# Two RWKV-6 layers: time mixing with per-head state scan, channel mixing

A Trainium2 kernel in raw Bass, and a series of changes to it. Each change is traced through the code, then its result is given.

The kernel runs two layers over four batches of 512 tokens by 512 channels, with one hand-written instruction stream per engine and nested `Fori` loops over layers and batches. PE fills four rotating PSUM banks `work` in the order of `JOBS`, and ACT or DVE empties each bank before PE reuses it, as the `full` and `LEFT` flags require. For each of four channel chunks, SP spreads rows of `vt` into a three-slot `ring`, DVE scans the state in 16 groups of four columns per batch, and PE reduces the results into `py`, which ACT and DVE normalise, scale and gate. `Flag.wait` turns a per-batch count into an absolute threshold `it * self.per + (n + self.primed)`. The residual goes through `xres` and `out`, and weights are loaded once per layer.

## The inputs

The reference program's inputs, by name, type and shape:

~~~text
x: float32 [4, 512, 512]
ctx_2048: float32 [4, 512, 512]
L0_xattn_ln1_w: float32 [512]
L0_xattn_ln1_b: float32 [512]
L0_xattn_ln2_w: float32 [512]
L0_xattn_ln2_b: float32 [512]
L0_xattn_maa_x: float32 [512]
L0_xattn_maa_w1: float32 [512, 160]
L0_xattn_maa_w2: float32 [5, 32, 512]
L0_xattn_maa_stack: float32 [5, 512]
L0_xattn_time_decay: float32 [512]
L0_xattn_decay_w1: float32 [512, 64]
L0_xattn_decay_w2: float32 [64, 512]
L0_xattn_faaaa: float32 [32, 16]
L0_xattn_Wr: float32 [512, 512]
L0_xattn_Wk: float32 [512, 512]
L0_xattn_Wv: float32 [512, 512]
L0_xattn_Wg: float32 [512, 512]
L0_xattn_Wo: float32 [512, 512]
L0_xattn_gn_w: float32 [512]
L0_xattn_gn_b: float32 [512]
L0_xattn_ffn_maa_k: float32 [512]
L0_xattn_ffn_maa_r: float32 [512]
L0_xattn_ffn_Wk: float32 [512, 512]
L0_xattn_ffn_Wr: float32 [512, 512]
L0_xattn_ffn_Wv: float32 [512, 512]
L1_xattn_ln1_w: float32 [512]
L1_xattn_ln1_b: float32 [512]
L1_xattn_ln2_w: float32 [512]
L1_xattn_ln2_b: float32 [512]
L1_xattn_maa_x: float32 [512]
L1_xattn_maa_w: float32 [512]
L1_xattn_maa_k: float32 [512]
L1_xattn_maa_v: float32 [512]
L1_xattn_maa_r: float32 [512]
L1_xattn_maa_g: float32 [512]
L1_xattn_maa_w1: float32 [512, 160]
L1_xattn_maa_w2: float32 [5, 32, 512]
L1_xattn_time_decay: float32 [512]
L1_xattn_decay_w1: float32 [512, 64]
L1_xattn_decay_w2: float32 [64, 512]
L1_xattn_faaaa: float32 [32, 16, 1]
L1_xattn_Wr: float32 [512, 512]
L1_xattn_Wk: float32 [512, 512]
L1_xattn_Wv: float32 [512, 512]
L1_xattn_Wg: float32 [512, 512]
L1_xattn_Wo: float32 [512, 512]
L1_xattn_gn_w: float32 [512]
L1_xattn_gn_b: float32 [512]
L1_xattn_fmaa_k: float32 [512]
L1_xattn_fmaa_r: float32 [512]
L1_xattn_fWk: float32 [512, 512]
L1_xattn_fWr: float32 [512, 512]
L1_xattn_fWv: float32 [512, 512]
~~~

## The kernel

This version passes the check below.

~~~python
import numpy as np
import concourse.bass as bass
from concourse import mybir
from contextlib import ExitStack
F32 = mybir.dt.float32
ALU = mybir.AluOpType
ACT = mybir.ActivationFunctionType
P = 128
LAYERS, B, T, C = 2, 4, 512, 512
H, S = 32, 16
CT, TT = C // P, T // P
DM, DD, NF = 32, 64, 5
EPS = 1e-5
VG = 4
GROUPS = S // VG
SLOTS = 3
NGROUP = CT * GROUPS
BW, BK, BR, BV, BG = range(NF)
LN1W, LN1B, MAAX, MAAW, MAAK, MAAR, MAAV, MAAG, TDECAY, UBONUS = range(10)
NVA = 10
MAA = {BW: MAAW, BK: MAAK, BR: MAAR, BV: MAAV, BG: MAAG}
GNW, GNB, LN2W, LN2B, FMK, FMR = range(6)
NVF = 6
WK, WR, WV, WG = range(4)
WO, FK, FR, FV = range(4)
IDENT, HMEAN, CENTRE, HONES, REDUCE = 0, 1, 2, 3, 4
NCONST = REDUCE + S
WORK = 4
JOBS = []
JOBS += [("xa", c) for c in range(CT)]
JOBS += [("maa_hidden", 0), ("maa_hidden", 1)]
JOBS += [("mix", BW, c) for c in range(CT)] + [("mix", BK, c) for c in range(CT)]
JOBS += [("decay_hidden",)]
JOBS += [("mix", f, c) for f in (BR, BV, BG) for c in range(CT)]
for _c in range(CT + 1):
    if _c < CT:
        JOBS += [("w", _c), ("k", _c), ("r", _c), ("v", _c)]
    if _c > 0:
        JOBS += [("g", _c - 1)]
JOBS += [("wo", t) for t in range(TT)]
JOBS += [("xc", c) for c in range(CT)]
JOBS += [("fk", c) for c in range(CT)]
JOBS += [("fr", t) for t in range(TT)]
JOBS += [("fv", t) for t in range(TT)]
BANK = {job: i % WORK for i, job in enumerate(JOBS)}
TURN = {job: i // WORK for i, job in enumerate(JOBS)}
PER_BANK = [sum(BANK[j] == b for j in JOBS) for b in range(WORK)]
MIX_ORDER = [(f, c) for f in (BW, BK, BR, BV, BG) for c in range(CT)]
class Flag:
    def __init__(self, sem, per, primed=0):
        self.sem, self.per, self.primed = sem, per, primed
    def wait(self, engine, it, n):
        engine.wait_ge(self.sem, it * self.per + (n + self.primed))
def build(nc, x, weights_a, weights_f, maa_w1, maa_w2, decay_w1, decay_w2, vectors_a, vectors_f, prev, s0, consts, out):
    ctx = ExitStack()
    with ctx:
        def sb(name, shape):
            return ctx.enter_context(nc.sbuf_tensor(name, shape, F32))
        def flag(name, per=1, primed=0):
            return Flag(ctx.enter_context(nc.semaphore(name)), per, primed)
        wa = sb("wa", [P, 4, CT, C])
        wf = sb("wf", [P, 4, CT, C])
        mw1 = sb("mw1", [P, CT, NF * DM])
        mw2 = sb("mw2", [P, 2, C])
        dw1 = sb("dw1", [P, CT, DD])
        dw2 = sb("dw2", [DD, C])
        va = sb("va", [P, NVA, CT])
        vf = sb("vf", [P, NVF, CT])
        bonus = sb("bonus", [P, CT, P])
        cst = sb("cst", [P, NCONST, P])
        pv = sb("pv", [P, B, 2, CT])
        st0 = sb("st0", [P, B, CT, S])
        xres = sb("xres", [P, TT, C])
        xa = sb("xa", [P, CT, T + 1])
        sx = sb("sx", [P, CT, T])
        mixed = sb("mixed", [P, 4, CT, T])
        hid = sb("hid", [P, T])
        hid4 = sb("hid4", [DM, T])
        dhid = sb("dhid", [DD, T])
        kt = sb("kt", [P, 2, T])
        rt = sb("rt", [P, 2, T])
        vt = sb("vt", [P, 2, T])
        wt = sb("wt", [P, 2, T])
        ring = sb("ring", [P, SLOTS, VG, T])
        states = sb("states", [P, VG, T])
        rk = sb("rk", [P, T])
        uv = sb("uv", [P, T])
        sq = sb("sq", [P, T])
        yn = sb("yn", [P, T])
        stats = sb("stats", [P, TT, 6])
        mv = sb("mv", [P, TT, 2])
        vareps = sb("vareps", [P, TT])
        power = sb("power", [P, TT])
        rstd = sb("rstd", [P, TT])
        eps = sb("eps", [P, 1])
        srow = sb("srow", [P, CT, S])
        xn = ring[:, 1]
        normed = mixed[:, 0]
        xxx = mixed[:, 1]
        SLOT = {BK: 0, BR: 1, BV: 2, BW: 3, BG: 3}
        gate = sx
        yg = xa
        sig = mixed[:, 3]
        xk2, xr2, kk, rr = (mixed[:, i] for i in range(4))
        scratch = [rk, uv]
        work = [ctx.enter_context(nc.psum_tensor(f"work{i}", [P, 512], F32)) for i in range(WORK)]
        py = [ctx.enter_context(nc.psum_tensor(f"py{i}", [P, 512], F32)) for i in range(2)]
        pbonus = ctx.enter_context(nc.psum_tensor("pbonus", [P, 512], F32))
        pvar = ctx.enter_context(nc.psum_tensor("pvar", [P, 512], F32))
        full = [flag(f"work_full{b}", PER_BANK[b]) for b in range(WORK)]
        consts_in = flag("consts_in")
        gates_passed = flag("gates_passed")
        power_ready = flag("power_ready")
        weights_a_in = flag("weights_a_in")
        weights_f_in = flag("weights_f_in")
        batch_done = flag("batch_done", TT, primed=1)
        bonus_ready = flag("bonus_ready")
        home = flag("home", 16)
        xn_in = flag("xn_in", 16)
        xres_in = flag("xres_in", 16)
        stats_done = flag("stats_done", 2 * TT)
        moments_done = flag("moments_done", 2 * TT)
        vareps_ready = flag("vareps_ready", 2)
        rstd_done = flag("rstd_done", 2)
        normed_ready = flag("normed_ready", 2 * TT)
        prev_ready = flag("prev_ready", 2)
        s0_ready = flag("s0_ready")
        xa_ready = flag("xa_ready", CT)
        sx_ready = flag("sx_ready", 2)
        xxx_ready = flag("xxx_ready", CT)
        hid_ready = flag("hid_ready", 2)
        dhid_ready = flag("dhid_ready")
        mterm_done = flag("mterm_done", NF * CT)
        mix_ready = flag("mix_ready", NF * CT)
        exp_done = flag("exp_done", CT)
        w_ready = flag("w_ready", CT)
        k_ready = flag("k_ready", CT)
        r_ready = flag("r_ready", CT)
        v_ready = flag("v_ready", CT)
        rk_ready = flag("rk_ready", CT)
        bonus_sum = flag("bonus_sum", CT)
        uv_ready = flag("uv_ready", CT)
        uses = [len(range(s, NGROUP, SLOTS)) for s in range(SLOTS)]
        vb_in = [flag(f"vb_in{s}", uses[s] * VG * 16) for s in range(SLOTS)]
        kv_done = flag("kv_done", NGROUP * 2)
        scan_done = flag("scan_done", NGROUP * VG)
        rs_ready = flag("rs_ready", NGROUP * 3)
        reduced = flag("reduced", NGROUP)
        sq_ready = flag("sq_ready", CT)
        var_ready = flag("var_ready", CT)
        yln_done = flag("yln_done", CT)
        ystd_done = flag("ystd_done", CT)
        yn_ready = flag("yn_ready", CT)
        affine_done = flag("affine_done", CT)
        gate_ready = flag("gate_ready", CT, primed=1)
        yz_done = flag("yz_done", CT)
        sig_ready = flag("sig_ready")
        yg_ready = flag("yg_ready", CT)
        xatt_ready = flag("xatt_ready", TT)
        xc_ready = flag("xc_ready", CT)
        xk2_ready = flag("xk2_ready", CT)
        xr2_ready = flag("xr2_ready", CT)
        relu_done = flag("relu_done", CT)
        kk_ready = flag("kk_ready", CT)
        rr_ready = flag("rr_ready", TT)
        gated_done = flag("gated_done", TT)
        LEFT = {}
        for c in range(CT):
            LEFT["xa", c] = xa_ready, c + 1
            LEFT["w", c] = exp_done, c + 1
            LEFT["k", c] = k_ready, c + 1
            LEFT["r", c] = r_ready, c + 1
            LEFT["v", c] = v_ready, c + 1
            LEFT["g", c] = gate_ready, c + 1
            LEFT["xc", c] = xc_ready, c + 1
            LEFT["fk", c] = relu_done, c + 1
        for t in range(TT):
            LEFT["wo", t] = xatt_ready, t + 1
            LEFT["fr", t] = rr_ready, t + 1
            LEFT["fv", t] = gated_done, t + 1
        for i in range(2):
            LEFT["maa_hidden", i] = hid_ready, i + 1
        for i, (f, c) in enumerate(MIX_ORDER):
            LEFT["mix", f, c] = mterm_done, i + 1
        LEFT["decay_hidden",] = dhid_ready, 1
        out_t = out.rearrange("b (i p) c -> b p i c", p=P)
        x_t = x.rearrange("b (i p) c -> b p i c", p=P)
        DMAS_A, DMAS_F = 5 + 4, 1 + 4
        def bank(job):
            return work[BANK[job]]
        def pass_gate(engine):
            engine.sem_inc(gates_passed.sem, 1)
        def take(engine, it, job):
            full[BANK[job]].wait(engine, it, TURN[job] + 1)
        def spread(c, v):
            rows = vt[:, c % 2]
            step = rows.ap[0][0]
            return bass.AP(rows.tensor, rows.offset + v * step, [[S * step, P // S], [0, S], [1, T]])
        block = ctx.enter_context(nc.Block())
        @block.sync
        def _(sp):
            for tile, src in ((cst, consts), (pv, prev), (st0, s0)):
                sp.dma_start(tile[:], src).then_inc(consts_in.sem, 16)
            with sp.Fori(0, LAYERS) as layer:
                gate_ready.wait(sp, layer * B, 0)
                pass_gate(sp)
                for tile, src in ((va, vectors_a), (mw1, maa_w1), (mw2, maa_w2), (dw1, decay_w1), (dw2, decay_w2)):
                    sp.dma_start(tile[:], src[bass.ds(layer, 1)][0]).then_inc(weights_a_in.sem, 16)
                for i in range(4):
                    sp.dma_start(wa[:, i], weights_a[bass.ds(layer, 1)][0, :, i]).then_inc(weights_a_in.sem, 16)
                batch_done.wait(sp, layer * B, 0)
                pass_gate(sp)
                sp.dma_start(vf[:], vectors_f[bass.ds(layer, 1)][0]).then_inc(weights_f_in.sem, 16)
                for i in range(4):
                    sp.dma_start(wf[:, i], weights_f[bass.ds(layer, 1)][0, :, i]).then_inc(weights_f_in.sem, 16)
                with sp.Fori(0, B) as b:
                    it = layer * B + b
                    for j in range(NGROUP):
                        c, q = j // GROUPS, j % GROUPS
                        if q == 0:
                            v_ready.wait(sp, it, c + 1)
                            pass_gate(sp)
                        if j >= SLOTS:
                            reduced.wait(sp, it, j - SLOTS + 1)
                        for i in range(VG):
                            sp.dma_start(ring[:, j % SLOTS, i], spread(c, VG * q + i)).then_inc(vb_in[j % SLOTS].sem, 16)
        @block.scalar
        def _(act):
            nc.scalar.nop().then_inc(gate_ready.sem, 1)
            act.dma_start(xn, x_t[0]).then_inc(xn_in.sem, 16)
            for b in range(B):
                act.dma_start(out[b], x[b]).then_inc(home.sem, 16)
            act.wait_ge(consts_in.sem, 3 * 16)
            act.wait_ge(power_ready.sem, 2)
            def leave(it, job, dst, func, done, **kw):
                take(act, it, job)
                nc.scalar.activation(dst, bank(job)[0:dst.shape[0], :], func, **kw).then_inc(done.sem, 1)
            def leave_w(it, c):
                leave(it, ("w", c), wt[:, c % 2], ACT.Exp, exp_done, bias=va[:, TDECAY, c:c + 1])
                exp_done.wait(act, it, c + 1)
                nc.scalar.activation(wt[:, c % 2], wt[:, c % 2], ACT.Exp, scale=-1.0).then_inc(w_ready.sem, 1)
            def leave_tile(it, name, c, dst, done):
                leave(it, (name, c), dst[:, c % 2], ACT.Identity, done)
            def square(it, c):
                reduced.wait(act, it, GROUPS * (c + 1))
                if c > 0:
                    var_ready.wait(act, it, c)
                nc.scalar.activation(sq[:], py[c % 2][:], ACT.Square).then_inc(sq_ready.sem, 1)
            def deviation(it, c):
                var_ready.wait(act, it, c + 1)
                if c > 0:
                    yz_done.wait(act, it, c)
                nc.scalar.activation(yn[:], pvar[:], ACT.Ln, bias=eps[:, 0:1]).then_inc(yln_done.sem, 1)
                yln_done.wait(act, it, c + 1)
                nc.scalar.activation(yn[:], yn[:], ACT.Exp, scale=-0.5).then_inc(ystd_done.sem, 1)
            def affine(it, c):
                yn_ready.wait(act, it, c + 1)
                nc.scalar.activation(yn[:], yn[:], ACT.Identity, scale=vf[:, GNW, c:c + 1],
                                     bias=vf[:, GNB, c:c + 1]).then_inc(affine_done.sem, 1)
            with act.Fori(0, LAYERS) as layer:
                act.wait_ge(weights_a_in.sem, layer * (16 * DMAS_A) + 16 * DMAS_A)
                act.wait_ge(weights_f_in.sem, layer * (16 * DMAS_F) + 16 * DMAS_F)
                with act.Fori(0, B) as b:
                    it = layer * B + b
                    nc.scalar.copy(srow[:], st0[:, bass.ds(b, 1)][:, 0]).then_inc(s0_ready.sem, 1)
                    nc.scalar.copy(xa[:, :, 0], pv[:, bass.ds(b, 1)][:, 0, 1]).then_inc(prev_ready.sem, 1)
                    for c in range(CT):
                        leave(it, ("xa", c), xa[:, c, 1:], ACT.Identity, xa_ready,
                              scale=va[:, LN1W, c:c + 1], bias=va[:, LN1B, c:c + 1])
                    leave(it, ("maa_hidden", 0), hid[:], ACT.Tanh, hid_ready)
                    leave(it, ("maa_hidden", 1), hid4[:], ACT.Tanh, hid_ready)
                    leave(it, ("decay_hidden",), dhid[:], ACT.Tanh, dhid_ready)
                    home.wait(act, it, 16 * B)
                    act.dma_start(xres[:], out_t[bass.ds(b, 1)][0]).then_inc(xres_in.sem, 16)
                    leave_w(it, 0)
                    leave_tile(it, "k", 0, kt, k_ready)
                    leave_tile(it, "r", 0, rt, r_ready)
                    leave_tile(it, "v", 0, vt, v_ready)
                    for c in range(CT):
                        if c > 0:
                            square(it, c - 1)
                        if c < CT - 1:
                            if c > 0:
                                rs_ready.wait(act, it, 3 * GROUPS * c)
                            leave_w(it, c + 1)
                            leave_tile(it, "k", c + 1, kt, k_ready)
                        else:
                            leave(it, ("g", c), gate[:, c], ACT.Identity, gate_ready)
                        if c > 0:
                            deviation(it, c - 1)
                        if c < CT - 1:
                            leave_tile(it, "r", c + 1, rt, r_ready)
                        if c > 0:
                            affine(it, c - 1)
                        if c < CT - 1:
                            leave_tile(it, "v", c + 1, vt, v_ready)
                            leave(it, ("g", c), gate[:, c], ACT.Identity, gate_ready)
                    gate_ready.wait(act, it, CT)
                    nc.scalar.activation(sig, gate[:], ACT.Sigmoid).then_inc(sig_ready.sem, 1)
                    square(it, CT - 1)
                    act.dma_start(xn, out_t[bass.ds((b + 1) % B, 1)][0]).then_inc(xn_in.sem, 16)
                    deviation(it, CT - 1)
                    affine(it, CT - 1)
                    take(act, it, ("xc", 0))
                    nc.scalar.copy(xa[:, :, 0], pv[:, bass.ds(b, 1)][:, 0, 0]).then_inc(prev_ready.sem, 1)
                    for c in range(CT):
                        leave(it, ("xc", c), xa[:, c, 1:], ACT.Identity, xc_ready,
                              scale=vf[:, LN2W, c:c + 1], bias=vf[:, LN2B, c:c + 1])
                    for c in range(CT):
                        leave(it, ("fk", c), kk[:, c], ACT.Relu, relu_done)
                        relu_done.wait(act, it, c + 1)
                        nc.scalar.activation(kk[:, c], kk[:, c], ACT.Square).then_inc(kk_ready.sem, 1)
                    for t in range(TT):
                        leave(it, ("fr", t), rr[:, t], ACT.Sigmoid, rr_ready)
                    batch_done.wait(act, it, TT)
                    act.dma_start(out_t[bass.ds(b, 1)][0], xres[:]).then_inc(home.sem, 16)
            act.wait_ge(home.sem, 16 * (B + LAYERS * B))
            act.wait_ge(xn_in.sem, 16 * (1 + LAYERS * B))
        @block.gpsimd
        def _(pool):
            nc.gpsimd.memset(power[:], -0.5).then_inc(power_ready.sem, 1)
            nc.gpsimd.memset(eps[:], EPS).then_inc(power_ready.sem, 1)
            pool.wait_ge(power_ready.sem, 2)
            with pool.Fori(0, 2 * LAYERS * B) as i:
                pool.wait_ge(vareps_ready.sem, i + 1)
                nc.gpsimd.tensor_tensor(rstd[:], vareps[:], power[:], ALU.pow).then_inc(rstd_done.sem, 1)
        @block.vector
        def _(dve):
            nc.vector.nop().then_inc(batch_done.sem, 1)
            dve.wait_ge(consts_in.sem, 3 * 16)
            def normalise(it, half, src):
                n = half * TT
                for t in range(TT):
                    if half:
                        xatt_ready.wait(dve, it, t + 1)
                    nc.vector.bn_stats(stats[:, t], src[:, t]).then_inc(stats_done.sem, 1)
                stats_done.wait(dve, it, n + TT)
                pass_gate(dve)
                for t in range(TT):
                    nc.vector.bn_aggr(mv[:, t], stats[:, t]).then_inc(moments_done.sem, 1)
                moments_done.wait(dve, it, n + TT)
                nc.vector.tensor_scalar(vareps[:], mv[:, :, 1], EPS, None, ALU.add).then_inc(vareps_ready.sem, 1)
                rstd_done.wait(dve, it, half + 1)
                for t in range(TT):
                    nc.vector.tensor_scalar(normed[:, t], src[:, t], mv[:, t, 0:1], rstd[:, t:t + 1],
                                            ALU.subtract, ALU.mult).then_inc(normed_ready.sem, 1)
            def mix_add(it, i):
                f, c = MIX_ORDER[i]
                mterm_done.wait(dve, it, i + 1)
                nc.vector.tensor_tensor(mixed[:, SLOT[f], c], scratch[i % 2][:], xa[:, c, 1:],
                                        ALU.add).then_inc(mix_ready.sem, 1)
            def ynorm(it, c):
                ystd_done.wait(dve, it, c + 1)
                nc.vector.tensor_tensor(yn[:], py[c % 2][:], yn[:], ALU.mult).then_inc(yn_ready.sem, 1)
            def ygate(it, c):
                affine_done.wait(dve, it, c + 1)
                gate_ready.wait(dve, it, c + 1)
                nc.vector.tensor_tensor(yg[:, c, 1:], yn[:], gate[:, c], ALU.mult).then_inc(yz_done.sem, 1)
            def group(it, j):
                c, q = j // GROUPS, j % GROUPS
                s, h = j % SLOTS, c % 2
                vb_in[s].wait(dve, it, (j // SLOTS + 1) * VG * 16)
                for i in range(2):
                    part = ring[:, s, 2 * i:2 * i + 2]
                    nc.vector.tensor_tensor(part, part, kt[:, h:h + 1].broadcast_to([P, 2, T]),
                                            ALU.mult).then_inc(kv_done.sem, 1)
                if q == 0:
                    w_ready.wait(dve, it, c + 1)
                if j > 0:
                    rs_ready.wait(dve, it, 3 * j)
                for i in range(VG):
                    kv_done.wait(dve, it, 2 * j + i // 2 + 1)
                    nc.vector.tensor_tensor_scan(states[:, i], wt[:, h], ring[:, s, i],
                                                 srow[:, c, VG * q + i:VG * q + i + 1],
                                                 ALU.mult, ALU.add).then_inc(scan_done.sem, 1)
                for i in range(2):
                    scan_done.wait(dve, it, VG * j + 2 * i + 2)
                    nc.vector.tensor_tensor(ring[:, s, 2 * i:2 * i + 2, 1:], states[:, 2 * i:2 * i + 2, 0:T - 1],
                                            rt[:, h:h + 1, 1:].broadcast_to([P, 2, T - 1]),
                                            ALU.mult).then_inc(rs_ready.sem, 1)
                nc.vector.tensor_scalar(ring[:, s, :, 0], srow[:, c, VG * q:VG * q + VG], rt[:, h, 0:1], None,
                                        ALU.mult).then_inc(rs_ready.sem, 1)
            with dve.Fori(0, LAYERS) as layer:
                dve.wait_ge(weights_a_in.sem, layer * (16 * DMAS_A) + 16 * DMAS_A)
                dve.wait_ge(weights_f_in.sem, layer * (16 * DMAS_F) + 16 * DMAS_F)
                for c in range(CT):
                    nc.vector.tensor_scalar(bonus[:, c], cst[:, HONES], va[:, UBONUS, c:c + 1], None,
                                            ALU.mult).then_inc(bonus_ready.sem, 1)
                with dve.Fori(0, B) as b:
                    it = layer * B + b
                    xn_in.wait(dve, it, 16)
                    normalise(it, 0, xn)
                    prev_ready.wait(dve, it, 1)
                    xa_ready.wait(dve, it, CT)
                    nc.vector.tensor_tensor(sx[:], xa[:, :, 0:T], xa[:, :, 1:], ALU.subtract).then_inc(sx_ready.sem, 1)
                    sx_ready.wait(dve, it, 1)
                    for c in range(CT):
                        nc.vector.scalar_tensor_tensor(xxx[:, c], sx[:, c], va[:, MAAX, c:c + 1], xa[:, c, 1:],
                                                       ALU.mult, ALU.add).then_inc(xxx_ready.sem, 1)
                    for i, (f, c) in enumerate(MIX_ORDER):
                        take(dve, it, ("mix", f, c))
                        if i >= 2:
                            mix_ready.wait(dve, it, i - 1)
                        if (f, c) == (BG, 0):
                            take(dve, it, ("decay_hidden",))
                        nc.vector.scalar_tensor_tensor(scratch[i % 2][:], bank(("mix", f, c))[:], va[:, MAA[f], c:c + 1],
                                                       sx[:, c], ALU.add, ALU.mult).then_inc(mterm_done.sem, 1)
                        if i > 0:
                            mix_add(it, i - 1)
                    mix_add(it, NF * CT - 1)
                    s0_ready.wait(dve, it, 1)
                    for c in range(CT):
                        k_ready.wait(dve, it, c + 1)
                        r_ready.wait(dve, it, c + 1)
                        v_ready.wait(dve, it, c + 1)
                        if c == 0:
                            mix_ready.wait(dve, it, NF * CT)
                        nc.vector.tensor_tensor(rk[:], rt[:, c % 2], kt[:, c % 2], ALU.mult).then_inc(rk_ready.sem, 1)
                        group(it, GROUPS * c)
                        bonus_sum.wait(dve, it, c + 1)
                        if c > 0:
                            reduced.wait(dve, it, GROUPS * c)
                        nc.vector.tensor_tensor(uv[:], pbonus[:], vt[:, c % 2], ALU.mult).then_inc(uv_ready.sem, 1)
                        group(it, GROUPS * c + 1)
                        if c > 0:
                            ynorm(it, c - 1)
                        group(it, GROUPS * c + 2)
                        if c > 0:
                            ygate(it, c - 1)
                        group(it, GROUPS * c + 3)
                    sig_ready.wait(dve, it, 1)
                    for c in range(CT - 1):
                        yz_done.wait(dve, it, c + 1)
                        nc.vector.tensor_tensor(yg[:, c, 1:], yg[:, c, 1:], sig[:, c], ALU.mult).then_inc(yg_ready.sem, 1)
                    ynorm(it, CT - 1)
                    ygate(it, CT - 1)
                    yz_done.wait(dve, it, CT)
                    nc.vector.tensor_tensor(yg[:, CT - 1, 1:], yg[:, CT - 1, 1:], sig[:, CT - 1],
                                            ALU.mult).then_inc(yg_ready.sem, 1)
                    xres_in.wait(dve, it, 16)
                    for t in range(TT):
                        take(dve, it, ("wo", t))
                        nc.vector.tensor_tensor(xres[:, t], bank(("wo", t))[:], xres[:, t], ALU.add).then_inc(xatt_ready.sem, 1)
                    normalise(it, 1, xres)
                    prev_ready.wait(dve, it, 2)
                    xc_ready.wait(dve, it, CT)
                    nc.vector.tensor_tensor(sx[:], xa[:, :, 0:T], xa[:, :, 1:], ALU.subtract).then_inc(sx_ready.sem, 1)
                    sx_ready.wait(dve, it, 2)
                    for dst, vector, ready in ((xk2, FMK, xk2_ready), (xr2, FMR, xr2_ready)):
                        for c in range(CT):
                            nc.vector.scalar_tensor_tensor(dst[:, c], sx[:, c], vf[:, vector, c:c + 1], xa[:, c, 1:],
                                                           ALU.mult, ALU.add).then_inc(ready.sem, 1)
                    for t in range(TT):
                        take(dve, it, ("fv", t))
                        rr_ready.wait(dve, it, t + 1)
                        if t >= 2:
                            batch_done.wait(dve, it, t - 1)
                        nc.vector.tensor_tensor(scratch[t % 2][:], bank(("fv", t))[:], rr[:, t], ALU.mult).then_inc(gated_done.sem, 1)
                        gated_done.wait(dve, it, t + 1)
                        nc.vector.tensor_tensor(xres[:, t], xres[:, t], scratch[t % 2][:], ALU.add).then_inc(batch_done.sem, 1)
        @block.tensor
        def _(pe):
            pe.wait_ge(consts_in.sem, 3 * 16)
            def enter(it, job):
                if TURN[job] > 0:
                    done, n = LEFT[JOBS[JOBS.index(job) - WORK]]
                    done.wait(pe, it, n)
            def filled(ins, job):
                ins.then_inc(full[BANK[job]].sem, 1)
            def project(it, job, weight, src, column, width=P):
                enter(it, job)
                for i in range(CT):
                    ins = nc.tensor.matmul(bank(job)[0:width, :], weight[:, i, column:column + width], src[:, i],
                                           start=i == 0, stop=i == CT - 1)
                filled(ins, job)
            def project_tokens(it, job, weight, src, t):
                enter(it, job)
                for i in range(CT):
                    ins = nc.tensor.matmul(bank(job)[:], src[:, i, P * t:P * (t + 1)], weight[:, i],
                                           start=i == 0, stop=i == CT - 1)
                filled(ins, job)
            def transposes(it, name, half):
                normed_ready.wait(pe, it, (half + 1) * TT)
                for c in range(CT):
                    enter(it, (name, c))
                    for t in range(TT):
                        ins = nc.tensor.transpose(bank((name, c))[:, P * t:P * (t + 1)], normed[:, t, P * c:P * (c + 1)],
                                                  cst[:, IDENT])
                    filled(ins, (name, c))
            def mixes(it, f):
                for c in range(CT):
                    job = ("mix", f, c)
                    enter(it, job)
                    lo = DM * f if f < 4 else 0
                    src = hid if f < 4 else hid4
                    filled(nc.tensor.matmul(bank(job)[:], mw2[lo:lo + DM, f // 4, P * c:P * (c + 1)], src[lo:lo + DM, :],
                                            start=True, stop=True), job)
            def project_w(it, c):
                dhid_ready.wait(pe, it, 1)
                enter(it, ("w", c))
                filled(nc.tensor.matmul(bank(("w", c))[:], dw2[:, P * c:P * (c + 1)], dhid[:], start=True, stop=True), ("w", c))
            def project_tile(it, name, which, f, c):
                mix_ready.wait(pe, it, (MIX_ORDER.index((f, CT - 1)) + 1))
                project(it, (name, c), wa[:, which], mixed[:, SLOT[f]], P * c)
            def reduce(it, j):
                c, q = j // GROUPS, j % GROUPS
                if q == 0 and c >= 2:
                    yn_ready.wait(pe, it, c - 1)
                rs_ready.wait(pe, it, 3 * (j + 1))
                for i in range(VG):
                    ins = nc.tensor.matmul(py[c % 2][:], cst[:, REDUCE + VG * q + i], ring[:, j % SLOTS, i],
                                           start=q == 0 and i == 0, stop=q == GROUPS - 1 and i == VG - 1)
                ins.then_inc(reduced.sem, 1)
            def variance(it, c):
                sq_ready.wait(pe, it, c + 1)
                if c > 0:
                    yln_done.wait(pe, it, c)
                nc.tensor.matmul(pvar[:], cst[:, HMEAN], sq[:], start=True, stop=True).then_inc(var_ready.sem, 1)
            with pe.Fori(0, LAYERS) as layer:
                pe.wait_ge(weights_a_in.sem, layer * (16 * DMAS_A) + 16 * DMAS_A)
                pe.wait_ge(weights_f_in.sem, layer * (16 * DMAS_F) + 16 * DMAS_F)
                pe.wait_ge(bonus_ready.sem, layer * CT + CT)
                pass_gate(pe)
                with pe.Fori(0, B) as b:
                    it = layer * B + b
                    transposes(it, "xa", 0)
                    xxx_ready.wait(pe, it, CT)
                    project(it, ("maa_hidden", 0), mw1, xxx, 0)
                    project(it, ("maa_hidden", 1), mw1, xxx, P, DM)
                    hid_ready.wait(pe, it, 2)
                    mixes(it, BW)
                    mixes(it, BK)
                    mix_ready.wait(pe, it, CT)
                    project(it, ("decay_hidden",), dw1, mixed[:, SLOT[BW]], 0, DD)
                    for f in (BR, BV, BG):
                        mixes(it, f)
                    project_w(it, 0)
                    project_tile(it, "k", WK, BK, 0)
                    project_tile(it, "r", WR, BR, 0)
                    project_tile(it, "v", WV, BV, 0)
                    for c in range(CT):
                        more = c < CT - 1
                        rk_ready.wait(pe, it, c + 1)
                        if c > 0:
                            uv_ready.wait(pe, it, c)
                        nc.tensor.matmul(pbonus[:], bonus[:, c], rk[:], start=True, stop=True).then_inc(bonus_sum.sem, 1)
                        reduce(it, GROUPS * c)
                        if c > 0:
                            variance(it, c - 1)
                        if more:
                            project_w(it, c + 1)
                            project_tile(it, "k", WK, BK, c + 1)
                        else:
                            project_tile(it, "g", WG, BG, c)
                        reduce(it, GROUPS * c + 1)
                        uv_ready.wait(pe, it, c + 1)
                        nc.tensor.matmul(py[c % 2][:], cst[:, CENTRE], uv[:], start=False, stop=False)
                        if more:
                            project_tile(it, "r", WR, BR, c + 1)
                        reduce(it, GROUPS * c + 2)
                        if more:
                            project_tile(it, "v", WV, BV, c + 1)
                        reduce(it, GROUPS * c + 3)
                        if more:
                            project_tile(it, "g", WG, BG, c)
                    variance(it, CT - 1)
                    yg_ready.wait(pe, it, CT)
                    for t in range(TT):
                        project_tokens(it, ("wo", t), wf[:, WO], yg[:, :, 1:], t)
                    transposes(it, "xc", 1)
                    xk2_ready.wait(pe, it, CT)
                    for c in range(CT):
                        project(it, ("fk", c), wf[:, FK], xk2, P * c)
                    xr2_ready.wait(pe, it, CT)
                    for t in range(TT):
                        project_tokens(it, ("fr", t), wf[:, FR], xr2, t)
                    kk_ready.wait(pe, it, CT)
                    for t in range(TT):
                        project_tokens(it, ("fv", t), wf[:, FV], kk, t)
def program(nc):
    shapes = {
        "x": [B, T, C], "weights_a": [LAYERS, P, 4, CT, C], "weights_f": [LAYERS, P, 4, CT, C],
        "maa_w1": [LAYERS, P, CT, NF * DM], "maa_w2": [LAYERS, P, 2, C], "decay_w1": [LAYERS, P, CT, DD],
        "decay_w2": [LAYERS, DD, C], "vectors_a": [LAYERS, P, NVA, CT], "vectors_f": [LAYERS, P, NVF, CT],
        "prev": [P, B, 2, CT], "s0": [P, B, CT, S], "consts": [P, NCONST, P],
    }
    args = {n: nc.dram_tensor(f"in_{n}", s, F32, kind="ExternalInput").ap() for n, s in shapes.items()}
    out = nc.dram_tensor("out", [B, T, C], F32, kind="ExternalOutput").ap()
    build(nc, *args.values(), out)
def constants():
    row = np.arange(P)
    same = (row[:, None] // S == row[None, :] // S).astype(np.float32)
    m = np.zeros((P, NCONST, P), np.float32)
    m[:, IDENT] = np.eye(P)
    m[:, HMEAN] = same / S
    m[:, CENTRE] = np.eye(P) - same / S
    m[:, HONES] = same
    for v in range(S):
        m[:, REDUCE + v] = same * ((row % S == v)[None, :] - 1.0 / S)
    return m
def kernel(**inputs):
    import concourse.bacc as bacc
    from concourse.bass_utils import run_bass_kernel_spmd
    a = {k: np.asarray(v) for k, v in inputs.items()}
    def both(names0, names1, lay):
        return np.ascontiguousarray(np.stack([lay([a["L0_xattn_" + n] if isinstance(n, str) else n for n in names0]),
                                              lay([a["L1_xattn_" + n] if isinstance(n, str) else n for n in names1])]))
    def rows(w):
        return w.reshape(CT, P, -1).transpose(1, 0, 2)
    def transposed(ws):
        return np.stack([rows(w.T) for w in ws], axis=1)
    def columns(vs):
        return np.stack([v.reshape(CT, P).T for v in vs], axis=1)
    order0, order1 = [1, 0, 3, 2, 4], [0, 1, 3, 2, 4]
    stack = a["L0_xattn_maa_stack"]
    def maa_in(names, order):
        w = a[names].reshape(C, NF, DM)[:, order].reshape(C, NF * DM)
        return rows(w)
    def maa_out(names, order):
        w = a[names][order]
        return np.stack([w[:4].reshape(4 * DM, C), np.concatenate([w[4]] * 4)], axis=1)
    ctx = a["ctx_2048"]
    feeds = {
        "x": a["x"],
        "weights_a": both(["Wk", "Wr", "Wv", "Wg"], ["Wk", "Wr", "Wv", "Wg"], transposed),
        "weights_f": both(["Wo", "ffn_Wk", "ffn_Wr", "ffn_Wv"], ["Wo", "fWk", "fWr", "fWv"], transposed),
        "maa_w1": np.stack([maa_in("L0_xattn_maa_w1", order0), maa_in("L1_xattn_maa_w1", order1)]),
        "maa_w2": np.stack([maa_out("L0_xattn_maa_w2", order0), maa_out("L1_xattn_maa_w2", order1)]),
        "decay_w1": both(["decay_w1"], ["decay_w1"], lambda w: rows(w[0])),
        "decay_w2": both(["decay_w2"], ["decay_w2"], lambda w: w[0]),
        "vectors_a": both(["ln1_w", "ln1_b", "maa_x", stack[1], stack[0], stack[3], stack[2], stack[4], "time_decay", "faaaa"],
                          ["ln1_w", "ln1_b", "maa_x", "maa_w", "maa_k", "maa_r", "maa_v", "maa_g", "time_decay", "faaaa"], columns),
        "vectors_f": both(["gn_w", "gn_b", "ln2_w", "ln2_b", "ffn_maa_k", "ffn_maa_r"],
                          ["gn_w", "gn_b", "ln2_w", "ln2_b", "fmaa_k", "fmaa_r"], columns),
        "prev": ctx[:, :2].reshape(B, 2, CT, P).transpose(3, 0, 1, 2),
        "s0": ctx[:, 2:2 + S].reshape(B, CT, P, S).transpose(2, 0, 1, 3),
        "consts": constants(),
    }
    feeds = {f"in_{n}": np.ascontiguousarray(v) for n, v in feeds.items()}
    nc = bacc.Bacc("TRN2", target_bir_lowering=False, num_devices=1)
    program(nc)
    result = run_bass_kernel_spmd(nc, [feeds], core_ids=[0])
    return result.results[0]["out"]
~~~

## The check

Each version is built for the chip and then run in the instruction-level simulator with its race detector on. The run must end, and the outputs must be finite and agree with the reference within bounds. A version can fail by a data race (a PSUM bank conflict among them), a semaphore race, a deadlock, NaN or inf, wrong values, a read of memory that it has not written, or a refusal by the build. The simulator fills memory that was never written with NaN and refuses most reads of bytes that still belong to an earlier tile.

## Change 1, to the kernel above

~~~diff
--- before.py
+++ after.py
@@ -514,13 +514,12 @@
             def variance(it, c):
                 sq_ready.wait(pe, it, c + 1)
                 if c > 0:
-                    yln_done.wait(pe, it, c)
+                    ystd_done.wait(pe, it, c)
                 nc.tensor.matmul(pvar[:], cst[:, HMEAN], sq[:], start=True, stop=True).then_inc(var_ready.sem, 1)
             with pe.Fori(0, LAYERS) as layer:
                 pe.wait_ge(weights_a_in.sem, layer * (16 * DMAS_A) + 16 * DMAS_A)
                 pe.wait_ge(weights_f_in.sem, layer * (16 * DMAS_F) + 16 * DMAS_F)
                 pe.wait_ge(bonus_ready.sem, layer * CT + CT)
-                pass_gate(pe)
                 with pe.Fori(0, B) as b:
                     it = layer * B + b
                     transposes(it, "xa", 0)
~~~

The change makes `variance` wait on `ystd_done` instead of `yln_done` for each `c > 0`, and removes the `pass_gate(pe)` that stood between the `bonus_ready` wait and the batch loop. Two things are to be checked: whether each read of `pvar` in `deviation` ends before `variance` overwrites it, with no cycle of waits, and whether PE's layer waits order `bonus`, `wa` and `wf` before its matmuls.

`deviation(it, c)` issues Ln from `pvar[:]` with `.then_inc(yln_done.sem, 1)`, holds ACT at `yln_done.wait(act, it, c + 1)`, and then issues the in-place Exp that adds to `ystd_done`. Both flags gain 4 per batch, so a count of c on `ystd_done` contains c finished reads of `pvar`. As to a circle, `variance(1)` and `variance(2)` stand in PE's passes 2 and 3, and `variance(3)` stands after the loop. Each awaits `deviation(c - 1)` in ACT's pass c. Up to that call, the pass needs `reduced`, bank fills and `var_ready` from PE's passes up to c, and `rs_ready` and `yz_done` from DVE's passes up to c - 1. All of these lie ahead of PE's new wait, so the waits form a chain.

`pass_gate` holds one statement, an add to `gates_passed.sem`, on which no engine waits. PE's three thresholds stay ahead of `pe.Fori(0, B)`: 9 DMAs × 16 = 144 per layer, 5 × 16 = 80 per layer, and 4 `bonus` writes per layer. The Trainium skill's page "DMA: Bandwidth & Descriptors" says the full 16 means the data has landed. The matmuls follow these waits in PE's stream, so `wa`, `wf` and `bonus` are complete when read.

Verdict: it passes the check.

Result: the version passed the check.

## Change 2, to the kernel above

~~~diff
--- before.py
+++ after.py
@@ -203,13 +203,11 @@
                 sp.dma_start(tile[:], src).then_inc(consts_in.sem, 16)
             with sp.Fori(0, LAYERS) as layer:
                 gate_ready.wait(sp, layer * B, 0)
-                pass_gate(sp)
                 for tile, src in ((va, vectors_a), (mw1, maa_w1), (mw2, maa_w2), (dw1, decay_w1), (dw2, decay_w2)):
                     sp.dma_start(tile[:], src[bass.ds(layer, 1)][0]).then_inc(weights_a_in.sem, 16)
                 for i in range(4):
                     sp.dma_start(wa[:, i], weights_a[bass.ds(layer, 1)][0, :, i]).then_inc(weights_a_in.sem, 16)
                 batch_done.wait(sp, layer * B, 0)
-                pass_gate(sp)
                 sp.dma_start(vf[:], vectors_f[bass.ds(layer, 1)][0]).then_inc(weights_f_in.sem, 16)
                 for i in range(4):
                     sp.dma_start(wf[:, i], weights_f[bass.ds(layer, 1)][0, :, i]).then_inc(weights_f_in.sem, 16)
@@ -219,7 +217,6 @@
                         c, q = j // GROUPS, j % GROUPS
                         if q == 0:
                             v_ready.wait(sp, it, c + 1)
-                            pass_gate(sp)
                         if j >= SLOTS:
                             reduced.wait(sp, it, j - SLOTS + 1)
                         for i in range(VG):
~~~

The change removes the three `pass_gate(sp)` calls in the sync block, after the waits on `gate_ready`, `batch_done` and `v_ready`. Two things are to be checked: whether the weight DMAs into `wa`, `wf` and their companions stay ordered after the previous layer's last reads, and whether the DMAs into `ring` stay ordered after both the write of `vt` and the `reduced` count that frees the slot.

`gate_ready.wait(sp, layer * B, 0)` asks for 1 in layer 0, which ACT's `nop` supplies, and for 4 × 4 + 1 = 17 in layer 1. The 17th add follows ACT's read of the bank of `("g", 3)` in batch 3, PE's last job on `wa`; PE's matmuls complete in order, and that job waited for all 20 `mix_ready` adds, which follow DVE's last reads of `va`; ACT's reads of `va` stand earlier in ACT's own stream. `batch_done.wait(sp, layer * B, 0)` likewise asks for 17, and its last add follows the last `fv` job on `wf`, which lies behind ACT's and DVE's last reads of `vf`. The Trainium skill's page "DMA: Bandwidth & Descriptors" places semaphore waits on the issuing sequencer, before dispatch. Both waits therefore hold back the weight DMAs behind them.

For `ring`, `v_ready.wait(sp, it, c + 1)` follows ACT's write of `vt[:, c % 2]`. At j = 4, 8 and 12 the `reduced` wait now comes directly after it, and both precede the four DMAs. `reduced` at j - 2 means that `reduce(j - 3)`, the last reader of slot j % 3, has finished. For j = 0 to 2, `v_ready` of chunk 0 lies behind PE's reduces of the previous batch and behind DVE's reads of `xn`, which is slot 1. The removed calls only added to `gates_passed.sem`, on which no engine waits.

Verdict: it passes the check.

Result: the version passed the check.

## Change 3, to the kernel above

~~~diff
--- before.py
+++ after.py
@@ -284,22 +284,16 @@
                                 rs_ready.wait(act, it, 3 * GROUPS * c)
                             leave_w(it, c + 1)
                             leave_tile(it, "k", c + 1, kt, k_ready)
-                        else:
-                            leave(it, ("g", c), gate[:, c], ACT.Identity, gate_ready)
-                        if c > 0:
-                            deviation(it, c - 1)
-                        if c < CT - 1:
-                            leave_tile(it, "r", c + 1, rt, r_ready)
                         if c > 0:
                             affine(it, c - 1)
                         if c < CT - 1:
+                            leave_tile(it, "r", c + 1, rt, r_ready)
                             leave_tile(it, "v", c + 1, vt, v_ready)
-                            leave(it, ("g", c), gate[:, c], ACT.Identity, gate_ready)
+                        leave(it, ("g", c), gate[:, c], ACT.Identity, gate_ready)
                     gate_ready.wait(act, it, CT)
                     nc.scalar.activation(sig, gate[:], ACT.Sigmoid).then_inc(sig_ready.sem, 1)
                     square(it, CT - 1)
                     act.dma_start(xn, out_t[bass.ds((b + 1) % B, 1)][0]).then_inc(xn_in.sem, 16)
-                    deviation(it, CT - 1)
                     affine(it, CT - 1)
                     take(act, it, ("xc", 0))
                     nc.scalar.copy(xa[:, :, 0], pv[:, bass.ds(b, 1)][:, 0, 0]).then_inc(prev_ready.sem, 1)
~~~

The change removes both calls of `deviation` from the scalar block and reorders the calls around them, with `affine` before the `r` tile and one shared `leave` for `g`. Two things are to be checked: whether `ystd_done` and `yln_done` reach the counts that `ynorm` and `variance` wait for, and whether the new order of `affine` and the bank leaves forms no cycle with PE and DVE.

The adds to `yln_done` and `ystd_done` stand in the body of `deviation`, and the diff takes out its two calls, `deviation(it, c - 1)` and `deviation(it, CT - 1)`. `ynorm(it, 0)` still holds DVE at `ystd_done.wait(dve, it, c + 1)`, which in the first batch asks for 0 × 4 + 1 = 1 against a count of 0. DVE arrives there in pass 1, after `group(it, 5)`, and stops. `variance(1)` would also want `yln_done` at 1, but it stands in PE's pass 2, which PE does not reach.

Six finished groups have put 6 × 3 = 18 on `rs_ready`. PE goes on through `reduce(5)` and the `r` projection for chunk 2, then `reduce(6)` asks for 3 × 7 = 21, which needs DVE's next group. ACT finishes `square(0)` and the `w` and `k` leaves of chunk 2, then `affine(it, 0)` waits for `yn_ready` at 1, which `ynorm(0)` would add. The move of `affine` ahead of the `r` leave makes no circle of its own, since `ynorm(0)` stands behind groups 0 to 5 and does not need that leave. SP waits for `v_ready` at 3, behind ACT. All of them stand behind DVE's wait on `ystd_done`.

Verdict: it deadlocks.

Result: the version deadlocked.

~~~text
DeadlockException: Deadlock detected!
simulate(): machine quiescent with 25 timeline(s) still parked — deadlock:
  The program has branches, so an instruction said to be still to come may never run.
  Core 0: DVE is stuck at I-976 (TensorTensor, kernel.py:348): ystd_done (Sem146) is 0 and must be >= 1. Nothing found on this core adds to it.
  Core 0: PE is stuck at I-1679 (Matmult, kernel.py:505): rs_ready (Sem141) is 18 and must be >= 21. DVE I-812 (TensorTensor, kernel.py:372) adds 1 on each pass of its l
~~~
